# A change to a kernel

A Trainium2 kernel in Tile for eight cores. Each change is traced through the code before it is run; then its result is given, and at the end why.

## The inputs

From the reference program:

~~~python
kernel_name = 'mk_prb_d1_jaxref_r4_10e0ce'
~~~

The reference program's inputs, by name, type and shape, before any split over the cores:

~~~text
L0_attn_x: bfloat16 [2, 2048, 256]
L0_attn_W_in: bfloat16 [256, 1024]
L0_attn_conv_w: bfloat16 [512, 4]
L0_attn_conv_b: bfloat16 [512]
L0_attn_W_x: bfloat16 [512, 96]
L0_attn_W_dt: bfloat16 [64, 512]
L0_attn_b_dt: bfloat16 [512]
L0_attn_A_log: bfloat16 [512, 16]
L0_attn_D: bfloat16 [512]
L0_attn_W_out: bfloat16 [512, 256]
L0_ffn_ln1_g: bfloat16 [256]
L0_ffn_ln1_b: bfloat16 [256]
L0_ffn_ln2_g: bfloat16 [256]
L0_ffn_ln2_b: bfloat16 [256]
L0_ffn_wq: bfloat16 [256, 256]
L0_ffn_bq: bfloat16 [256]
L0_ffn_wk: bfloat16 [256, 256]
L0_ffn_bk: bfloat16 [256]
L0_ffn_wv: bfloat16 [256, 256]
L0_ffn_bv: bfloat16 [256]
L0_ffn_wo: bfloat16 [256, 256]
L0_ffn_bo: bfloat16 [256]
L0_ffn_gate_w: bfloat16 [256, 8]
L0_ffn_gate_b: bfloat16 [8]
L0_ffn_w1: bfloat16 [8, 256, 1024]
L0_ffn_b1: bfloat16 [8, 1024]
L0_ffn_w2: bfloat16 [8, 1024, 256]
L0_ffn_b2: bfloat16 [8, 256]
~~~

## The kernel

This version passes the check below. Parts that the changes do not touch are left out, as marked.

~~~python
from contextlib import ExitStack
import concourse.bass as bass
from concourse import mybir
from concourse.kernels.custom_comms import collective
from concourse.kernels.custom_comms.operand import DstId, remote_transfer
from concourse.kernels.custom_comms.subchip_allgather import NODE, plan
from concourse.libnrt import PhysicalAddress
ACT = mybir.ActivationFunctionType
ALU = mybir.AluOpType
AX = mybir.AxisListType
BF = mybir.dt.bfloat16
F32 = mybir.dt.float32
I32 = mybir.dt.int32
I16 = mybir.dt.int16
U32 = mybir.dt.uint32
EPS = 1e-5
ALPHA2 = 3.75 * 3.75
QUADS = [[0, 1, 2, 3], [4, 5, 6, 7]]
NPRE = 5
NFIX = 9
NBLK = 11
def input_shard_spec():
    return {
        "L0_attn_x": ("core_a", None, None),
        "L0_attn_W_dt": (None, ("core_b", "hbm")),
        "L0_attn_b_dt": (("core_b", "hbm"),),
        "L0_attn_A_log": (("core_b", "hbm"), None),
        "L0_attn_D": (("core_b", "hbm"),),
    }
def kernel(tc, ins, outs):
    nc = tc.nc
    P = {k.replace("L0_attn_", "a_").replace("L0_ffn_", "f_"): v for k, v in ins.items()}
    V, S, G, T, SY = nc.vector, nc.scalar, nc.gpsimd, nc.tensor, nc.sync
    with ExitStack() as es:
        p0 = es.enter_context(tc.tile_pool(name="p0", bufs=1))
        att = es.enter_context(tc.tile_pool(name="att", bufs=1))
        ps = es.enter_context(tc.tile_pool(name="ps", bufs=1, space=bass.MemoryType.PSUM))
        mb = es.enter_context(tc.tile_pool(name="mb", bufs=1))
        st_es = ExitStack()
        st = st_es.enter_context(tc.tile_pool(name="st", bufs=1))
        def SP(nm):
            return ps.tile([128, 2, 512], F32, name=nm, tag="S", bufs=2)
        def MP(shape, dt=F32, nm="m"):
            return ps.tile(shape, dt, name=nm, tag="m", bufs=1)
        def YP(shape, dt=F32, nm="y"):
            return ps.tile(shape, dt, name=nm, tag="y", bufs=2)
# ... lines 47 to 60 left out
        ET = mybir.EngineType
# ... lines 62 to 64 left out
        def wload(nm, src, pool, eng, n):
            t = pool.tile([128, 2, n], BF, name=nm)
            eng.dma_start(out=t[:], in_=src.rearrange("(k p) f -> p k f", p=128))
            return t
        def vecload(nm, src, n, eng, pool=p0):
            tb = pool.tile([128, n], BF, name=nm + "b")
            eng.dma_start(out=tb[:], in_=src[:].rearrange("(k p) -> p k", p=128))
            tf = pool.tile([128, n], F32, name=nm)
            return tb, tf
        wq = wload("wq", P["f_wq"][:, :], st, S, 256)
        wk = wload("wk", P["f_wk"][:, :], st, S, 256)
        epst = p0.tile([128, 1], F32, name="epst")
        V.memset(epst[:], EPS)
        tiny = p0.tile([128, 1], F32, name="tiny")
        V.memset(tiny[:], 1e-6)
        jk = p0.tile([128, 1], F32, name="jk")
        S.activation(jk[:], epst[:], ACT.Sqrt)
        eps2 = p0.tile([128, 1], F32, name="eps2")
        V.memset(eps2[:], EPS * EPS)
        c4 = SY.partition_id() % 4
        xo = p0.tile([128, 4, 256], BF, name="xo")
        SY.dma_start(out=xo[:], in_=x[0, bass.ds(c4 * 512, 512), :].rearrange("(t p) f -> p t f", p=128))
        xh = st.tile([3, 256], BF, name="xh")
        SY.dma_start(out=xh[:], in_=x[0, bass.ds((c4 * 512 + 2045) % 2048, 3), :])
        win = wload("win", P["a_W_in"][:, :], st, SY, 1024)
        cwb = st.tile([128, 2048], BF, name="cwb")
        SY.dma_start(out=cwb[:], in_=P["a_conv_w"][:, :].rearrange("c j -> (c j)").unsqueeze(0).to_broadcast([128, 2048]))
        g1b, g1 = vecload("g1", P["f_ln1_g"], 2, S)
        b1b, b1v = vecload("b1v", P["f_ln1_b"], 2, S)
        bq_pad = p0.tile([128, 4], BF, name="bq_pad")
# ... lines 95 to 98 left out
        wx = st.tile([128, 4, 96], BF, name="wx")
        S.dma_start(out=wx[:], in_=P["a_W_x"][:, :].rearrange("(k p) f -> p k f", p=128))
        wv = wload("wv", P["f_wv"][:, :], st, SY, 256)
        bv_bc = p0.tile([128, 256], BF, name="bv_bc")
        SY.dma_start(out=bv_bc[:], in_=P["f_bv"][:].unsqueeze(0).to_broadcast([128, 256]))
        wdt = st.tile([64, 128], BF, name="wdt")
        SY.dma_start(out=wdt[:], in_=P["a_W_dt"][:, :])
        Dv_b, Dv = vecload("Dv", P["a_D"], 1, SY)
        bdt_b, bdt = vecload("bdt", P["a_b_dt"], 1, SY)
        alog_b = p0.tile([128, 16], BF, name="alog_b")
        SY.dma_start(out=alog_b[:], in_=P["a_A_log"][:, :])
        bo_bc = p0.tile([128, 256], BF, name="bo_bc")
        SY.dma_start(out=bo_bc[:], in_=P["f_bo"][:].unsqueeze(0).to_broadcast([128, 256]))
        wout = p0.tile([128, 4, 256], BF, name="wout")
        wo_pad = p0.tile([128, 4, 256], BF, name="wo_pad")
        gb_bc = p0.tile([128, 8], BF, name="gb_bc")
        gwb = p0.tile([128, 2, 8], BF, name="gwb")
        b1e = p0.tile([128, 1024], BF, name="b1e")
        b2e = p0.tile([128, 256], BF, name="b2e")
        ident = p0.tile([128, 128], BF, name="ident")
        identf = p0.tile([128, 128], F32, name="identf")
        onesf = p0.tile([128, 128], F32, name="onesf")
        onesb = p0.tile([128, 128], BF, name="onesb")
        V.memset(onesb[:], 1.0)
        V.memset(onesf[:], 1.0)
        G.affine_select(out=ident[:], in_=onesb[:], compare_op=ALU.is_equal, fill=0.0, base=0, pattern=[[-1, 128]], channel_multiplier=1)
        av0 = ps.tile([128, 2, 256], F32, name="av0")
        V.memset(av0[:], 0.0)
        wqp = st.tile([128, 2, 4, 128], BF, name="wqp")
        wkp = st.tile([128, 2, 4, 128], BF, name="wkp")
        V.memset(wqp[:], 0.0)
        V.memset(wkp[:], 0.0)
        hm = st.tile([3, 4], F32, name="hm")
        hmo = st.tile([3, 1], F32, name="hmo")
        aux1 = p0.tile([128, 1], F32, name="aux1")
        bmask = st.tile([128, 128], BF, name="bmask")
        self4 = p0.tile([128, 4], F32, name="self4")
        bsum4 = p0.tile([128, 4], BF, name="bsum4")
        xnh = st.tile([128, 256], BF, name="xnh")
        for t_ in (aux1, bmask, self4, bsum4, xnh):
            G.memset(t_[:], 0.0)
        for j in range(4):
            r = slice(32 * j, 32 * j + 32)
            G.memset(aux1[32 * j:32 * j + 1, :], 1.0)
            G.memset(bmask[r, r], ALPHA2)
            G.memset(self4[32 * j:32 * j + 1, j:j + 1], 1.0)
            G.memset(bsum4[r, j:j + 1], 1.0)
        G.memset(hm[:], 1.0)
        G.memset(hm[:, 0:1], 0.0)
        pg4 = G.partition_id() % 4
        G.tensor_copy(hmo[:], hm[:, bass.ds(pg4, 1)])
        wu = ps.tile([128, 2, 128], F32, name="wu", tag="y", bufs=2)
        for i in range(60):
            T.matmul(wu[:, i % 2, :], lhsT=ident[:], rhs=ident[:], start=True, stop=True)
        stt = st.tile([128, 21, 6], F32, name="stt")
        mv = p0.tile([128, 21, 2], F32, name="mv")
        sq2 = st.tile([128, 2, 5], F32, name="sq2")
        rr = p0.tile([128, 2, 5], F32, name="rr")
        nn = p0.tile([128, 2, 5], F32, name="nn")
        G.memset(mv[:, 20, :], 1.0)
        def ln_stats(t, src):
            V.bn_stats(out=stt[:, t, :], in_=src)
            V.bn_aggr(out=mv[:, t, :], in_=stt[:, t, :])
        def rstd(sl):
            S.activation(sq2[:, 0, :], mv[:, sl, 1], ACT.Sqrt, bias=epst[:])
            S.activation(sq2[:, 1, :], mv[:, sl, 1], ACT.Sqrt, bias=eps2[:], scale=1.0 + EPS)
            V.reciprocal(rr[:], sq2[:])
            V.scalar_tensor_tensor(nn[:], mv[:, sl, 0].unsqueeze(1).to_broadcast([128, 2, 5]), -1.0, rr[:], ALU.mult, ALU.mult)
        OWN = slice(16, 21)
        v16 = lambda t, k: t[:, k].rearrange("p g (j c) -> p (g j) c", j=4)[:, :, 1:17]
        for k in range(2):
            V.tensor_scalar(v16(wqp, k), wq[:, k, :].rearrange("p (h d) -> p h d", d=16), 0.25, None, ALU.mult)
# ... lines 171 to 173 left out
        V.bn_stats(out=stt[0:3, 20, :], in_=xh[:])
        for t in range(4):
            V.bn_aggr(out=mv[:, 16 + t, :], in_=stt[:, 16 + t, :])
        V.bn_aggr(out=mv[0:3, 20, :], in_=stt[0:3, 20, :])
# ... lines 178 to 180 left out
        wc = [st.tile([128, 2, 512], BF, name=f"wc{j}") for j in range(4)]
        def wcmul(j, eng):
            cwj = cwb[:].rearrange("p (c j) -> p j c", j=4)[:, j, :]
            eng.tensor_tensor(wc[j][:], win[:, :, 0:512], cwj.unsqueeze(1).to_broadcast([128, 2, 512]), ALU.mult)
        wcmul(2, G)
        wcmul(3, G)
        def bank_bf(tile):
            return tile[:].rearrange("p a b -> p (a b)").bitcast(BF)[:, 0:1024].rearrange("p (k n) -> p k n", k=2)
        hnTo = st.tile([128, 2, 512], BF, name="hnTo")
        xnTo = st.tile([128, 2, 515], BF, name="xnTo")
        tp = bank_bf(SP("tp"))
        hn = st.tile([128, 4, 256], BF, name="hn")
        for i in range(4):
            V.tensor_scalar(hn[:, i, :], xo[:, i, :], rr[:, 1, i:i + 1], nn[:, 1, i:i + 1], ALU.mult, ALU.add)
            for k in range(2):
                T.transpose(tp[:, k, 128 * i:128 * i + 128], hn[:, i, 128 * k:128 * k + 128], ident[:])
        S.activation(hnTo[:, 0, :], tp[:, 0, :], ACT.Identity, bias=b1v[:, 0:1], scale=g1[:, 0:1])
        V.tensor_scalar(hnTo[:, 1, :], tp[:, 1, :], g1[:, 1:2], b1v[:, 1:2], ALU.mult, ALU.add)
        kbias = p0.tile([128, 4], F32, name="kbias")
        kbp = MP([128, 4])
        for g in range(4):
            for k in range(2):
                T.matmul(kbp[:, g:g + 1], lhsT=wkp[:, k, g, :], rhs=b1b[:, k:k + 1], start=(k == 0), stop=(k == 1))
        V.tensor_scalar(kbias[:], kbp[:], -1.0, aux1[:], ALU.mult, ALU.add)
        kv0m = st.tile([128, 1600], BF, name="kv0m")
        k13m = st.tile([128, 1536], BF, name="k13m")
        kv0 = att.tile([128, 4, 1600], BF, name="kv0")
        k13 = att.tile([128, 4, 1536], BF, name="k13")
        vm = kv0m[:, 512:1600].rearrange("p (t h c) -> p t h c", t=4, h=16)
        G.memset(vm[:, :, :, 0:1], 1.0)
        def qk_mm(w, g, tile):
            for k in range(2):
                T.matmul(tile, lhsT=w[:, k, g, :], rhs=hnTo[:, k, :], start=(k == 0), stop=(k == 1))
        k0p = YP([128, 512], nm="kp")
        qk_mm(wkp, 0, k0p[:])
        S.activation(kv0m[:, 0:512], k0p[:], ACT.Identity, bias=kbias[:, 0:1])
        for h in range(2):
            vp = YP([128, 2, 256], nm="vp") if h == 0 else MP([128, 2, 256], nm="vp")
            for i in range(2):
                for k in range(2):
                    T.matmul(vp[:, i, :], lhsT=hnTo[:, k, 256 * h + 128 * i:256 * h + 128 * i + 128], rhs=wv[:, k, :], start=(k == 0), stop=(k == 1))
            V.tensor_tensor(vm[:, 2 * h:2 * h + 2, :, 1:17], vp[:].rearrange("p t (h d) -> p t h d", d=16), bv_bc[:].rearrange("p (h d) -> p h d", d=16).unsqueeze(1).to_broadcast([128, 2, 16, 16]), ALU.add)
        quad_exchange(kv0[:], lambda d: kv0m[:])
        wkg = st.tile([128, 2, 512], BF, name="wkg")
        for k in range(2):
            V.tensor_scalar(wkg[:, k, :], wkp[:, k].rearrange("p g c -> p (g c)"), g1[:, k:k + 1], None, ALU.mult)
        qbias = p0.tile([128, 4], F32, name="qbias")
        V.tensor_scalar(qbias[:], bq_pad[:], 0.25, None, ALU.mult)
        def kslice(g, kt):
            if g == 0:
                return kv0[:, kt // 4, 128 * (kt % 4):128 * (kt % 4) + 128]
            return k13[:, kt // 4, 512 * (g - 1) + 128 * (kt % 4):512 * (g - 1) + 128 * (kt % 4) + 128]
        def vslice(h, kt):
            c = 512 + 272 * (kt % 4) + 17 * h
            return kv0[:, kt // 4, c:c + 17]
        cvh = st.tile([128, 4], F32, name="cvh")
        V.tensor_copy(cvb[:], cvb_b[:])
        V.tensor_scalar(cvh[:], cvb[:], 0.5, None, ALU.mult)
        wxh = st.tile([128, 4, 96], BF, name="wxh")
        V.tensor_scalar(wxh[:], wx[:], 0.5, None, ALU.mult)
        qT0 = st.tile([128, 4, 512], BF, name="qT0")
        qT = [att.tile([128, 512], BF, name=f"qTa{g}") for g in range(4)]
        tq = st.tile([128, 4, 512], BF, name="tq")
        xso = st.tile([128, 4, 512], BF, name="xso")
        reso = st.tile([128, 4, 512], BF, name="reso")
        G.tensor_copy(identf[:], ident[:])
        cp2 = {}
        def conv_own_tokens(c):
            cp2[c] = YP([128, 512], nm="cps")
            cps = cp2[c][:]
            i = 0
            for j in (2, 3, 0, 1):
                for k in range(2):
                    T.matmul(cps, lhsT=wc[j][:, k, 128 * c:128 * c + 128], rhs=xnTo[:, k, j:j + 512], start=(i == 0), stop=(i == 7))
                    i += 1
        def silu_own_tokens(c):
            cps = cp2[c][:]
            t_ = st.tile([128, 512], BF, name="sit", bufs=2)
            S.activation(t_[:], cps, ACT.Tanh, scale=0.5, bias=cvh[:, c:c + 1])
            V.tensor_scalar(t_[:], t_[:], 1.0, None, ALU.add)
            V.scalar_tensor_tensor(xso[:, c, :], cps, cvb[:, c:c + 1], t_[:], ALU.add, ALU.mult)
        def res_own_tokens(c):
            rp_ = YP([128, 512], nm="rps")
            for k in range(2):
                T.matmul(rp_[:], lhsT=win[:, k, 512 + 128 * c:640 + 128 * c], rhs=xnTo[:, k, 3:515], start=(k == 0), stop=(k == 1))
            yield
            t_ = st.tile([128, 512], BF, name="sit", bufs=2)
            S.activation(t_[:], rp_[:], ACT.Tanh, scale=0.5)
            yield
            V.tensor_scalar(t_[:], t_[:], 1.0, None, ALU.add)
            V.tensor_tensor(reso[:, c, :], rp_[:], t_[:], ALU.mult)
        def qvar(g):
            qm = YP([128, 512], nm="qm")
            T.matmul(qm[:], lhsT=mblk[:, g, :], rhs=qT0[:, g, :], start=True, stop=True)
            V.tensor_tensor(tq[:, g, :], qm[:], qT0[:, g, :], ALU.mult)
        def keep_warm(n):
            jt = YP([128, 512], nm="jt")
            for _ in range(n):
                T.matmul(jt[:], lhsT=ident[:], rhs=hnTo[:, 0, :], start=True, stop=True)
        def place_aux(sqt, g, tile_of):
            npad = st.tile([128, 4, 4, 32], BF, name="npad", tag="npad", bufs=4) if tile_of is None else tile_of
            G.memset(npad[:], 0.0)
            V.tensor_scalar(npad[:, :, :, 0], sqt[:, :, 4 * g:4 * g + 4], -1.0, None, ALU.mult)
            pp = MP([128, 512], nm="pp")
            for t in range(4):
                T.matmul(pp[:, 128 * t:128 * t + 128], lhsT=npad[:, t].rearrange("p j c -> p (j c)"), rhs=ident[:], start=True, stop=True)
            V.tensor_tensor(qT[g][:], pp[:], qT0[:, g, :], ALU.add)
        xd_d = nc.dram_tensor("xd_d", [96, 512], BF)
        xg_d = nc.dram_tensor("xg_d", [4, 96, 512], BF)
        oT = att.tile([128, 4, 512], BF, name="oT")
        rlall = p0.tile([128, 4, 16], F32, name="rlall")
        pend = []
        qbd = [att.tile([128, 4, 256], BF, name=f"qbd{i}") for i in range(2)]
        for t_ in qbd:
            G.memset(t_[:], 0.0)
        def spread(s, g):
            for j in range(4):
                V.tensor_copy(qbd[g % 2][32 * j:32 * j + 32, j, :], qT[g][32 * j:32 * j + 32, 256 * s:256 * s + 256])
        def unit_s(s, g, kp):
            out = []
            for pr in range(2):
                sp = SP("sps")
                for i in range(2):
                    T.matmul(sp[:, i, :], lhsT=kslice(g, 2 * kp + i), rhs=qbd[g % 2][:, 2 * pr:2 * pr + 2, :].rearrange("p a t -> p (a t)"), start=True, stop=True)
                pe = att.tile([128, 2, 512], BF, name="pe", bufs=4)
                S.activation(pe[:], sp[:], ACT.Exp)
                out.append(pe)
            pend.append((s, g, kp, out))
            if kp == 2 and (s, g) != (1, 3):
                spread(*((s, g + 1) if g < 3 else (1, 0)))
        def unit_av():
            s, g, kp, pt = pend.pop(0)
            av = av0[:, g % 2, :]
            for i in range(2):
                for j in range(4):
                    T.matmul(av[32 * j:32 * j + 17, :], lhsT=vslice(4 * g + j, 2 * kp + i), rhs=pt[j // 2][:, i, 256 * (j % 2):256 * (j % 2) + 256], start=(kp == 0 and i == 0), stop=(kp == 7 and i == 1))
            if kp == 7:
                norms.append(norm_steps(s, g, av))
        norms = []
        def norm_steps(s, g, av):
            yield
            yield
            yield
            oraw = att.tile([128, 256], F32, name="oraw", bufs=1)
            V.tensor_copy(oraw[:], av)
            yield
            yield
            yield
            lp = MP([128, 2, 4], nm="lp")
            for t in range(2):
                T.matmul(lp[:, t, :], lhsT=oraw[:, 128 * t:128 * t + 128], rhs=self4[:], start=True, stop=True)
            yield 1
            rl = rlall[:, 2 * s:2 * s + 2, 4 * g:4 * g + 4]
            V.reciprocal(rl, lp[:])
            rpad = att.tile([128, 2, 4, 32], F32, name="rpad", bufs=1)
            V.tensor_copy(rpad[:], rl.unsqueeze(3).to_broadcast([128, 2, 4, 32]))
            yield
            yield
            yield
            rp = MP([128, 256], nm="rp")
            for t in range(2):
                T.matmul(rp[:, 128 * t:128 * t + 128], lhsT=rpad[:, t].rearrange("p j c -> p (j c)"), rhs=identf[:], start=True, stop=True)
            yield 1
            V.tensor_tensor(oT[:, g, 256 * s:256 * s + 256], oraw[:], rp[:], ALU.mult)
            yield
        g2b, g2 = vecload("g2", P["f_ln2_g"], 2, SY)
        b2b, b2v = vecload("b2v", P["f_ln2_b"], 2, SY)
        xnb = p0.tile([128, 4, 256], F32, name="xnb")
        utri = p0.tile([128, 128], BF, name="utri")
        nhalf = p0.tile([128, 2], F32, name="nhalf")
        gw2 = p0.tile([128, 2, 8], F32, name="gw2")
        gconst = p0.tile([128, 8], F32, name="gconst")
        iota8 = p0.tile([128, 8], F32, name="iota8")
        iotan = p0.tile([128, 512], I16, name="iotan")
        iotab = p0.tile([128, NBLK], F32, name="iotab")
        iotap = p0.tile([128, NBLK], F32, name="iotap")
        ohz = p0.tile([128, 4, 128], BF, name="ohz")
        def own_residual():
            for t in range(4):
                V.tensor_scalar(xnb[:, t, :], xo[:, t, :], mv[:, 16 + t, 0:1], rr[:, 0, t:t + 1], ALU.subtract, ALU.mult)
            G.tensor_tensor(xnb[:], xnb[:], bo_bc[:].unsqueeze(1).to_broadcast([128, 4, 256]), ALU.add)
        def late_constants():
            yield
            own_residual()
            V.tensor_copy(g2[:], g2b[:])
            V.tensor_copy(b2v[:], b2b[:])
            SY.dma_start(out=wout[:], in_=P["a_W_out"][:, :].rearrange("(k p) f -> p k f", p=128))
            G.memset(wo_pad[:], 0.0)
            for j in range(4):
                SY.dma_start(out=wo_pad[32 * j + 1:32 * j + 17, :, :], in_=P["f_wo"][:, :].rearrange("(g j d) n -> j d g n", g=4, j=4)[j])
            SY.dma_start(out=gb_bc[:], in_=P["f_gate_b"][:].unsqueeze(0).to_broadcast([128, 8]))
            SY.dma_start(out=gwb[:], in_=P["f_gate_w"][:, :].rearrange("(k p) e -> p k e", p=128))
            G.memset(b1e[:], 0.0)
# ... lines 374 to 378 left out
            gwf = st.tile([128, 2, 8], F32, name="gwf")
            b2bc = st.tile([128, 2, 128], F32, name="b2bc")
            V.tensor_copy(gwf[:], gwb[:])
            for k in range(2):
                V.tensor_scalar(gw2[:, k, :], gwf[:, k, :], g2[:, k:k + 1], None, ALU.mult)
                V.tensor_scalar(b2bc[:, k, :], onesf[:], b2v[:, k:k + 1], None, ALU.mult)
            yield
            gcp = MP([128, 8])
            for k in range(2):
                T.matmul(gcp[:], lhsT=b2bc[:, k, :], rhs=gwf[:, k, :], start=(k == 0), stop=(k == 1))
            V.tensor_tensor(gconst[:], gcp[:], gb_bc[:], ALU.add)
            G.iota(iota8[:], pattern=[[1, 8]], base=0, channel_multiplier=0, allow_small_or_imprecise_dtypes=True)
            G.iota(iotan[:], pattern=[[1, 512]], base=0, channel_multiplier=0, allow_small_or_imprecise_dtypes=True)
            G.iota(iotab[:], pattern=[[1, NBLK]], base=0, channel_multiplier=0, allow_small_or_imprecise_dtypes=True)
            G.iota(iotap[:], pattern=[[128, NBLK]], base=0, channel_multiplier=1, allow_small_or_imprecise_dtypes=True)
            G.memset(ohz[:], 0.0)
            yield
        units = [(s, g, kp) for s in range(2) for g in range(4) for kp in range(8)]
        qs = SP("qps")
        qpt = [qs[:, 0, :], qs[:, 1, :], YP([128, 512], nm="qp")[:], YP([128, 512], nm="qp")[:]]
        for g in range(4):
            qk_mm(wqp, g, qpt[g])
        for g in range(4):
            S.activation(qT0[:, g, :], qpt[g], ACT.Identity, bias=qbias[:, g:g + 1])
        mps = MP([128, 4, 128])
        for g in range(4):
            for k in range(2):
                T.matmul(mps[:, g, :], lhsT=wkg[:, k, 128 * g:128 * (g + 1)], rhs=wkg[:, k, 128 * g:128 * (g + 1)], start=(k == 0), stop=(k == 1))
        mblk = st.tile([128, 4, 128], BF, name="mblk")
        V.tensor_tensor(mblk[:], mps[:], bmask[:].unsqueeze(1).to_broadcast([128, 4, 128]), ALU.mult)
        tpo = bank_bf(SP("tpo"))
        xn = st.tile([128, 4, 256], BF, name="xn")
# ... lines 411 to 415 left out
        V.tensor_tensor(nn[0:3, 0, 4:5], nn[0:3, 0, 4:5], hmo[:], ALU.mult)
        V.tensor_scalar(xnh[0:3, :], xh[:], rr[0:3, 0, 4:5], nn[0:3, 0, 4:5], ALU.mult, ALU.add)
        tph = MP([128, 2, 128], BF, nm="tph")
        for k in range(2):
            T.transpose(tph[:, k, :], xnh[:, 128 * k:128 * k + 128], ident[:])
        V.tensor_copy(xnTo[:, :, 0:3], tph[:, :, 0:3])
        V.tensor_copy(xnTo[:, :, 3:515], tpo[:, :, :])
# ... lines 423 to 425 left out
        for g in range(4):
            qvar(g)
        k3p = MP([128, 512], nm="kp")
        qk_mm(wkp, 3, k3p[:])
        kpt = [ks[:, 0, :], ks[:, 1, :], k3p[:]]
        for g in range(1, 4):
            S.activation(k13m[:, 512 * g - 512:512 * g], kpt[g - 1], ACT.Identity, bias=kbias[:, g:g + 1])
        vps = MP([128, 4, 16], nm="vps")
        for t in range(4):
            for g in range(4):
                T.matmul(vps[:, t, 4 * g:4 * g + 4], lhsT=tq[:, g, 128 * t:128 * t + 128], rhs=bsum4[:], start=True, stop=True)
        sq = st.tile([128, 4, 16], F32, name="sq")
        S.activation(sq[:], vps[:], ACT.Sqrt, bias=tiny[:])
        quad_exchange(k13[:], lambda d: k13m[:])
        keep_warm(4)
        place_aux(sq, 0, None)
        spread(0, 0)
        keep_warm(5)
        unit_s(*units[0])
        wcmul(0, V)
        wcmul(1, V)
        place_aux(sq, 1, None)
        conv_own_tokens(0)
        unit_s(*units[1])
        unit_av()
        conv_own_tokens(1)
        silu_own_tokens(0)
# ... lines 453 to 466 left out
        unit_av()
        xdp = MP([96, 512])
        for c in range(4):
            T.matmul(xdp[:], lhsT=wxh[:, c, :], rhs=xso[:, c, :], start=(c == 0), stop=(c == 3))
        xd = st.tile([96, 512], BF, name="xd")
        V.tensor_copy(xd[:], xdp[:])
        SY.dma_start(out=xd_d[:, :], in_=xd[:])
        xs = p0.tile([128, 4, 512], BF, name="xs")
        sres = p0.tile([128, 4, 512], BF, name="sres")
        collective(tc, "AllGather", ALU.bypass, QUADS, [xd_d[:, :]], [xg_d[:, :, :]])
        quad_exchange(xs[:], lambda d: xso[:, d, :])
        for d_, s_ in ((Dv, Dv_b), (bdt, bdt_b)):
            V.tensor_copy(d_[:], s_[:])
        Dvh = p0.tile([128, 1], F32, name="Dvh")
        V.tensor_scalar(Dvh[:], Dv[:], 0.5, None, ALU.mult)
        An = p0.tile([128, 16], F32, name="An")
        S.activation(An[:], alog_b[:], ACT.Exp)
        V.tensor_scalar(An[:], An[:], -1.0, None, ALU.mult)
        for _ in late_constants():
            pass
        m1.close()
        dt = p0.tile([128, 2048], F32, name="dt")
        dtx = p0.tile([128, 2048], BF, name="dtx")
        def dt_front():
            dtr = st.tile([64, 4, 512], BF, name="dtr")
            SY.dma_start(out=dtr[:], in_=xg_d[:, 0:64, :].rearrange("r p t -> p r t"))
            for q in range(4):
                dps = YP([128, 512], nm="dps")
                T.matmul(dps[:], lhsT=wdt[:], rhs=dtr[:, q, :], start=True, stop=True)
                if q % 2:
                    yield
                    S.activation(dt[:, 512 * q - 512:512 * q], dprev[:], ACT.Softplus, bias=bdt[:])
                    S.activation(dt[:, 512 * q:512 * q + 512], dps[:], ACT.Softplus, bias=bdt[:])
                dprev = dps
        def dtx_half(cp):
            V.scalar_tensor_tensor(dtx[:, 1024 * cp:1024 * cp + 1024], dt[:, 1024 * cp:1024 * cp + 1024], 0.5, xs[:, 2 * cp:2 * cp + 2, :].rearrange("p a t -> p (a t)"), ALU.mult, ALU.mult)
        carry = p0.tile([128, 16], F32, name="carry")
        ypt = {}
        MB = {}
        def m_l(c, n):
            bct = [mb.tile([128, 1024], BF, name=f"bc{b}", bufs=(2, 3)[b]) for b in range(2)]
            MB[(c, n)] = bct
            for b in range(2):
                SY.dma_start(out=bct[b][:].rearrange("p (r t) -> p r t", r=2), in_=xg_d[2 * c:2 * c + 2, 64 + 16 * b + n, :].unsqueeze(0).to_broadcast([128, 2, 512]))
        def m_a(c, n):
            sl = slice(1024 * c, 1024 * c + 1024)
            bct = MB[(c, n)]
            dA = mb.tile([128, 1024], F32, name="dA", bufs=2)
            S.activation(dA[:], dt[:, sl], ACT.Exp, scale=An[:, n:n + 1])
            dB = mb.tile([128, 1024], BF, name="dB", bufs=2)
            G.tensor_tensor(dB[:], dtx[:, sl], bct[0][:], ALU.mult)
            MB[(c, n)] = (bct, dA, dB)
        def m_b(c, n):
            bct, dA, dB = MB[(c, n)]
            hh = mb.tile([128, 1024], BF, name="hh", bufs=2)
            V.tensor_tensor_scan(hh[:], dA[:], dB[:], 0.0 if c == 0 else carry[:, n:n + 1], ALU.mult, ALU.add)
            if c < 1:
                G.tensor_copy(carry[:, n:n + 1], hh[:, 1023:1024])
            hc = mb.tile([128, 1024], BF, name="hc", bufs=3)
            (G if n % 4 == 3 else V).tensor_tensor(hc[:], hh[:], bct[1][:], ALU.mult)
            MB[(c, n)] = hc
        def m_c(c, n):
            if n == 0:
                ypt[c] = [YP([128, 512], nm="yps") for _ in range(2)]
            hc = MB.pop((c, n))
            for h in range(2):
                T.matmul(ypt[c][h][:], lhsT=ident[:], rhs=hc[:, 512 * h:512 * h + 512], start=(n == 0), stop=(n == 15))
            if n == 15:
                for h in range(2):
                    q = 2 * c + h
                    yt = mb.tile([128, 512], BF, name="yt", tag="yt", bufs=1)
                    V.scalar_tensor_tensor(yt[:], xs[:, q, :], Dvh[:], ypt[c][h][:], ALU.mult, ALU.add)
                    V.scalar_tensor_tensor(sres[:, q, :], yt[:], 0.5, sres[:, q, :], ALU.mult, ALU.mult)
        ACC = [xnb[:, 2 * s:2 * s + 2, :] for s in range(2)]
        D = {}
        def TP(s, shape, dt=F32, nm="tpm"):
            if s == 0:
                return MP(shape, dt, nm=nm)
            return ps.tile(shape, dt, name=nm, tag="S", bufs=2)
        def warm(s, n):
            if s == 1:
                for _ in range(n):
                    T.matmul(av0[:, 0, :], lhsT=ident[:], rhs=oT[:, 0, 0:256], start=True, stop=True)
        def pre(s):
            x1 = mm.tile([128, 2, 256], F32, name="x1", bufs=1)
            z = mm.tile([128, 2, 256], F32, name="z", bufs=1)
            zT = mm.tile([128, 2, 256], F32, name="zT", bufs=1)
            sto = mm.tile([128, 2, 6], F32, name="sto")
            mvo = mm.tile([128, 2, 2], F32, name="mvo")
# ... lines 556 to 565 left out
            r2 = mm.tile([128, 2], F32, name="r2")
            V.tensor_scalar(r2[:], mvo[:, :, 1], EPS, None, ALU.add)
            G.tensor_tensor(r2[:], r2[:], nhalf[:], ALU.pow)
            for _ in range(6):
                yield
            for t in range(2):
                V.tensor_scalar(z[:, t, :], x1[:, t, :], mvo[:, t, 0:1], r2[:, t:t + 1], ALU.subtract, ALU.mult)
                G.tensor_copy(zb[:, 2 * s + t, :], z[:, t, :])
            for _ in range(5):
                yield
            ztp = TP(s, [128, 2, 256], nm="ztp")
            for t in range(2):
                for k in range(2):
                    T.transpose(ztp[:, k, 128 * t:128 * t + 128], z[:, t, 128 * k:128 * k + 128], identf[:])
            warm(s, 4)
            yield 1
            V.tensor_copy(zT[:], ztp[:])
            xr = ACC[s]
            G.tensor_tensor(xr, x1[:], xo[:, 2 * s:2 * s + 2, :], ALU.add)
            for _ in range(5):
                yield
            lgp = TP(s, [128, 2, 8], nm="lgp")
            for t in range(2):
                for k in range(2):
                    T.matmul(lgp[:, t, :], lhsT=zT[:, k, 128 * t:128 * t + 128], rhs=gw2[:, k, :], start=(k == 0), stop=(k == 1))
            warm(s, 8)
            yield 1
            lg = mm.tile([128, 2, 8], F32, name="lg")
            V.tensor_tensor(lg[:], lgp[:], gconst[:].unsqueeze(1).to_broadcast([128, 2, 8]), ALU.add)
            mx8 = mm.tile([128, 2, 8], F32, name="mx8")
            ix8 = mm.tile([128, 2, 8], U32, name="ix8")
# ... lines 597 to 599 left out
            idxf = mm.tile([128, 2], F32, name="idxf")
            V.tensor_copy(idxf[:], ix8[:, :, 0])
            oh = ohz[:, 2 * s:2 * s + 2, 0:8]
            V.tensor_tensor(oh, iota8[:].unsqueeze(1).to_broadcast([128, 2, 8]), idxf[:].unsqueeze(2).to_broadcast([128, 2, 8]), ALU.is_equal)
            yield
        CH = ((0, 512), (512, 512), (1024, 128), (1152, 256))
        def route():
            rkp = TP(1, [128, 5, 8], nm="rkp")
            for t in range(4):
                for u in range(t):
                    T.matmul(rkp[:, t, :], lhsT=onesb[:], rhs=ohz[:, u, 0:8], start=(u == 0), stop=False)
                T.matmul(rkp[:, t, :], lhsT=utri[:], rhs=ohz[:, t, 0:8], start=(t == 0), stop=True)
            for u in range(4):
                T.matmul(rkp[:, 4, :], lhsT=onesb[:], rhs=ohz[:, u, 0:8], start=(u == 0), stop=(u == 3))
            warm(1, 20)
            rk = mm.tile([128, 5, 8], F32, name="rk")
            V.tensor_copy(rk[:], rkp[:])
            ni = mm.tile([128, 8], I32, name="ni")
            V.tensor_scalar(ni[:], rk[:, 4, :], 127.0, None, ALU.add)
            V.tensor_single_scalar(ni[:], ni[:], 7, ALU.arith_shift_right)
            nb = mm.tile([128, 8], F32, name="nb")
            V.tensor_copy(nb[:], ni[:])
            ex = mm.tile([128, 8], F32, name="ex")
            V.tensor_tensor_scan(ex[:], onesf[:, 0:8], nb[:], 0.0, ALU.mult, ALU.add)
            V.tensor_tensor(ex[:], ex[:], nb[:], ALU.subtract)
            cmp = mm.tile([128, NBLK, 8], F32, name="cmp")
            V.tensor_tensor(cmp[:], iotab[:].unsqueeze(2).to_broadcast([128, NBLK, 8]), ex[:].unsqueeze(1).to_broadcast([128, NBLK, 8]), ALU.is_ge)
            eb = mm.tile([128, NBLK], F32, name="eb")
            V.tensor_reduce(eb[:], cmp[:], AX.X, ALU.add)
            V.tensor_scalar(eb[:], eb[:], -1.0, None, ALU.add)
            ebi = mm.tile([128, NBLK], I32, name="ebi")
            V.tensor_copy(ebi[:], eb[:])
            eoh = mm.tile([128, NBLK], BF, name="eoh")
            V.tensor_scalar(eoh[:], eb[:], iotap[:, 0:1], None, ALU.is_equal)
            ereg = {}
            def experts(a, b):
                _, r = nc.values_load_multi_w_load_instructions(ebi[0:1, a:b], engines=[ET.PE], min_val=0, max_val=7)
                ereg.update(zip(range(a, b), r))
            D[5] = experts
            warm(1, 12)
            experts(0, 2)
            pa = mm.tile([128, 4, 8], F32, name="pa")
            V.scalar_tensor_tensor(pa[:], ex[:].unsqueeze(1).to_broadcast([128, 4, 8]), 128.0, rk[:, 0:4, :], ALU.mult, ALU.add)
            V.tensor_tensor(pa[:], pa[:], ohz[:, :, 0:8], ALU.mult)
            pos = OUT["pos"]
            V.tensor_reduce(pos[:, 0, :], pa[:], AX.X, ALU.add)
            for c in range(1, 4):
                V.tensor_scalar(pos[:, c, :], pos[:, 0, :], -float(CH[c][0]), None, ALU.add)
            bp = MP([128, 8, NBLK], nm="bp")
            for f in range(8):
                T.matmul(bp[:, f, :], lhsT=b1e[:, 128 * f:128 * f + 128], rhs=eoh[:], start=True, stop=True)
            blkb = OUT["blkb"]
            V.tensor_copy(blkb[:], bp[:])
            XT = OUT["XT"]
            D[0] = (ereg, blkb, XT, pos)
            over = mm.tile([128, 1], F32, name="over")
            V.tensor_tensor(over[:], ex[:, 7:8], nb[:, 7:8], ALU.add)
            D[4] = over
        def select(c):
            o, w = CH[c]
            pos = D[0][3]
            pds = [att.tile([128, 2, w], BF, name="pd", tag="pe", bufs=4) for _ in range(2)]
            for t in range(4):
                V.tensor_scalar(pds[t // 2][:, t % 2, :], iotan[:, 0:w], pos[:, c, t:t + 1], None, ALU.is_equal)
            return pds
        def gather_mm(dst, k, pds, t, w):
            T.matmul(dst, lhsT=zb[:, t, 128 * k:128 * k + 128], rhs=pds[t // 2][:, t % 2, 0:w], start=(t == 0), stop=(t == 3))
        def gather_out(k, c, src):
            o, w = CH[c]
            S.activation(D[0][2][:, k, o:o + w], src, ACT.Identity, scale=g2[:, k:k + 1], bias=b2v[:, k:k + 1])
        def gather(c):
            o, w = CH[c]
            pds = select(c)
            xp = SP("xp")
            for k in range(2):
                for t in range(4):
                    gather_mm(xp[:, k, 0:w], k, pds, t, w)
            gather_out(0, c, xp[:, 0, 0:w])
            V.tensor_scalar(D[0][2][:, 1, o:o + w], xp[:, 1, 0:w], g2[:, 1:2], b2v[:, 1:2], ALU.mult, ALU.add)
        def side_groups():
            groups = []
            pos = D[0][3]
            dg = mm.tile([128, 4, 128], F32, name="dg", tag="zT", bufs=1)
            for t in range(4):
                G.tensor_scalar(dg[:, t, :], identf[:], pos[:, 0, t:t + 1], 1.0, ALU.mult, ALU.mult)
            posb = mm.tile([128, 512], F32, name="posb", tag="z", bufs=1)
            D[1] = posb
            pds1 = select(1)
            hold = {}
            def new(nm):
                def f():
                    hold["t"] = MP([128, 512], nm=nm)
                return f
            for k in range(2):
                groups.append((new("xpk"), [lambda t=t, k=k: gather_mm(hold["t"][:], k, pds1, t, 512) for t in range(4)], lambda k=k: gather_out(k, 1, hold["t"][:])))
            groups.append((new("pbp"), [lambda t=t: T.matmul(hold["t"][:, 128 * t:128 * t + 128], lhsT=onesf[:], rhs=dg[:, t, :], start=True, stop=True) for t in range(4)], lambda: S.activation(posb[:], hold["t"][:], ACT.Copy)))
            groups.append((new("ohp"), [lambda t=t: T.matmul(hold["t"][:, 128 * t:128 * t + 128], lhsT=ohz[:, t, :], rhs=ident[:], start=True, stop=True) for t in range(4)], lambda: S.activation(OUT["ohT"][:], hold["t"][:], ACT.Copy)))
            def c2_new():
                hold["p2"] = select(2)
                hold["t"] = MP([128, 512], nm="xp2")
            def c2_out():
                for k in range(2):
                    gather_out(k, 2, hold["t"][:, 128 * k:128 * k + 128])
            groups.append((c2_new, [lambda t=t, k=k: gather_mm(hold["t"][:, 128 * k:128 * k + 128], k, hold["p2"], t, 128) for k in range(2) for t in range(4)], c2_out))
            for sl in range(2):
                def wmm(sl, t, c):
                    tt = 2 * sl + t
                    T.matmul(hold["t"][:, 256 * t:256 * t + 256], lhsT=yo[:, c, 128 * tt:128 * tt + 128], rhs=wout[:, c, :], start=(c == 0), stop=(c == 3))
                groups.append((new("yw"), [lambda sl=sl, t=t, c=c: wmm(sl, t, c) for t in range(2) for c in range(4)],
                               lambda sl=sl: V.tensor_tensor(ACC[sl], hold["t"][:].rearrange("p (t f) -> p t f", t=2), ACC[sl], ALU.add)))
            for sl in range(2):
                def emm(sl, t, q):
                    tsl = slice(256 * sl + 128 * t, 256 * sl + 128 * t + 128)
                    dst = hold["t"][:, 256 * t:256 * t + 256]
                    if q < 0:
                        T.matmul(dst, lhsT=OUT["ohT"][:, tsl], rhs=b2e[:], start=True, stop=False)
                    else:
                        T.matmul(dst, lhsT=OUT["PT"][q][:, tsl], rhs=OUT["ysb"][:, q, :], start=False, stop=(q == NPRE - 1))
                groups.append((new("ep"), [lambda sl=sl, t=t, q=q: emm(sl, t, q) for t in range(2) for q in range(-1, NPRE)],
                               lambda sl=sl: V.tensor_tensor(ACC[sl], hold["t"][:].rearrange("p (t f) -> p t f", t=2), ACC[sl], ALU.add)))
            return groups
        def place_rows(q):
            V.tensor_scalar(OUT["PT"][q], D[1][:], iotap[:, q:q + 1], None, ALU.is_equal)
        def moe(blocks, groups):
            ereg, blkb, XT, pos = D[0]
            ysb = OUT["ysb"]
            rows = list(range(NBLK)) if groups else []
            def up(b):
                mp = SP("mp")
                alloc, mms, evac = groups.pop(0) if groups else (None, [], None)
                mms = list(mms)
                if alloc:
                    alloc()
                for i in range(16):
                    f, k = i // 2, i % 2
                    T.matmul(mp[:, f // 4, 128 * (f % 4):128 * (f % 4) + 128], lhsT=w1[:, bass.ds(ereg[b], 1), k, 128 * f:128 * f + 128].rearrange("p a f -> p (a f)"), rhs=XT[:, k, 128 * b:128 * b + 128], start=(k == 0), stop=(k == 1))
                    if k and mms:
                        mms.pop(0)()
                        if len(mms) > 7 - f:
                            mms.pop(0)()
                if evac:
                    evac()
                mid = mb.tile([128, 8, 128], BF, name="mid", tag="hh", bufs=2)
                V.tensor_tensor(mid[:], mp[:].rearrange("p h (f c) -> p (h f) c", f=4), blkb[:, :, b].unsqueeze(2).to_broadcast([128, 8, 128]), ALU.add)
                S.activation(mid[:], mid[:], ACT.Relu)
                return mid
            def down(b, mid):
                yp = YP([128, 256], nm="ypy")
                for f in range(8):
                    T.matmul(yp[:], lhsT=mid[:, f, :], rhs=w2[:, bass.ds(ereg[b], 1), f, :].rearrange("p a f -> p (a f)"), start=(f == 0), stop=(f == 7))
                V.tensor_copy(ysb[:, b, :], yp[:])
            prev = None
            for i, b in enumerate(blocks):
                cur = up(b)
                if b == 1:
                    D[5](5, NBLK)
                if prev is not None:
                    down(*prev)
                if i >= 3:
                    for _ in range(3):
                        if rows:
                            place_rows(rows.pop(0))
                prev = (b, cur)
            down(*prev)
            for alloc, mms, evac in groups:
                alloc()
                for f in mms:
                    f()
                evac()
        def finish(t):
            ysb, PT = OUT["ysb"], OUT["PT"]
            tsl = slice(128 * t, 128 * t + 128)
            fp = TP(1, [128, 256], nm="fp")
            for q in range(NPRE, NBLK):
                T.matmul(fp[:], lhsT=PT[q][:, tsl], rhs=ysb[:, q, :], start=(q == NPRE), stop=(q == NBLK - 1))
            oo = OUT["oo"][t]
            V.tensor_tensor(oo[:], fp[:], ACC[t // 2][:, t % 2, :], ALU.add)
        def send(oos):
            with tc.collective(replica_groups=[list(range(8))], shared_outs=evs, sems=4) as cc:
                for t in range(4):
                    cc.remote_dma_broadcast_einops(evs[t], oos[t][:], remote_sem=cc.sems[t], repeat="R p f -> S p R f")
                for t in range(4):
                    cc.wait_inc(cc.sems[t], 16, acquire=[evs[t]])
                    SY.dma_start(out=outs[0][:, :, :].rearrange("b (c t p) f -> t p (b c) f", c=4, t=4)[t], in_=evs[t])
        def redo_with_max():
# ... lines 785 to 788 left out
            for g in range(4):
                mx = mm.tile([128, 4, 4], F32, name="mx", bufs=2)
                for sl in range(2):
                    spread(sl, g)
                    for j in range(4):
                        for t in range(2):
                            mr = mm.tile([128, 4], F32, name="mr", bufs=2)
                            for r in range(4):
                                sp = MP([128, 512], nm="mxp")
                                T.matmul(sp[:], lhsT=qbd[g % 2][:, j, 128 * t:128 * t + 128], rhs=kv0[:, r, 0:512] if g == 0 else k13[:, r, 512 * g - 512:512 * g], start=True, stop=True)
                                V.tensor_reduce(mr[:, r:r + 1], sp[:], AX.X, ALU.max)
                            V.tensor_reduce(mx[:, 2 * sl + t, j:j + 1], mr[:], AX.X, ALU.max)
                npad = att.tile([128, 4, 4, 32], BF, name="npadm", tag="pe", bufs=4)
                G.memset(npad[:], 0.0)
                V.tensor_scalar(npad[:, :, :, 0], mx[:], -1.0, None, ALU.mult)
                pp = MP([128, 512], nm="ppm")
                for t in range(4):
                    T.matmul(pp[:, 128 * t:128 * t + 128], lhsT=npad[:, t].rearrange("p j c -> p (j c)"), rhs=ident[:], start=True, stop=True)
# ... lines 807 to 814 left out
        def front():
            for q in range(4):
                yield from res_own_tokens(q)
            quad_exchange(sres[:], lambda d: reso[:, d, :])
            yield
            yield from dt_front()
            dtx_half(0)
            yield
            dtx_half(1)
            yield
            ready.append(1)
# ... lines 826 to 828 left out
        def mstep():
            i = mi[0]
            if i < 32:
                m_l(*mu[i])
            if 1 <= i < 33:
                m_a(*mu[i - 1])
            if 2 <= i < 34:
                m_b(*mu[i - 2])
            if 4 <= i < 36:
                m_c(*mu[i - 4])
            mi[0] += 1
# ... lines 840 to 846 left out
        END = object()
# ... lines 848 to 876 left out
        for u in range(6, 64):
# ... lines 878 to 881 left out
            for _ in range(2):
                if fr is not None and next(fr, END) is END:
                    fr = None
                    st_es.close()
                    wp = es.enter_context(tc.tile_pool(name="wp", bufs=1))
                    mm = es.enter_context(tc.tile_pool(name="mm", bufs=1))
                    w1 = wp.tile([128, 8, 2, 1024], BF, name="w1")
                    w2 = wp.tile([128, 8, 8, 256], BF, name="w2")
                    wl = list(range(8))
                    zb = mm.tile([128, 4, 256], BF, name="zb")
# ... lines 892 to 910 left out
        yo = dt[:, 0:1024].bitcast(BF).rearrange("p (c t) -> p c t", c=4)
        quad_exchange(yo, lambda d: sres[:, d, :])
        OUT = {"ohT": mm.tile([128, 512], BF, name="ohT"), "ysb": mm.tile([128, NBLK, 256], BF, name="ysb"),
               "pos": mm.tile([128, 4, 4], F32, name="pos"), "blkb": mm.tile([128, 8, NBLK], F32, name="blkb"), "XT": mm.tile([128, 2, 128 * NBLK], BF, name="XT")}
        pt4 = [mb.tile([128, 4, 512], BF, name="PTa", tag="dA", bufs=2) for _ in range(2)]
        pt2 = [mb.tile([128, 2, 512], BF, name="PTb", tag="hc", bufs=3) for _ in range(2)]
        OUT["PT"] = [pt4[q // 4][:, q % 4, :] for q in range(8)] + [pt2[(q - 8) // 2][:, q % 2, :] for q in range(8, NBLK)]
        OUT["oo"] = [mm.tile([128, 256], BF, name="oo", bufs=4) for _ in range(4)]
        for _ in pre(1):
            pass
        rng = mm.tile([128, 64], F32, name="rng")
# ... lines 922 to 924 left out
        cnt = mm.tile([128, 1], F32, name="cnt")
# ... lines 926 to 928 left out
        bad = mm.tile([128, 1], I32, name="bad")
# ... lines 930 to 933 left out
        extra = mm.tile([128, 1], I32, name="extra")
# ... lines 935 to 964 left out
~~~

## The check

Each version is built for the chip and then run in the instruction-level simulator with its race detector on. The run must end, and the outputs must be finite and agree with the reference within bounds. A version can fail by a data race, a semaphore race, a deadlock, NaN or inf, wrong values, a read of memory that it has not written, or a refusal by the build. The simulator fills memory that was never written with NaN and refuses most reads of bytes that still belong to an earlier tile. Tile gives a tile its slot at its first write; tiles of one tag take their slots in the order in which the code first writes them, while other ready work may be reordered; a deadlock over slots is found when the kernel is built.

## Change 1, to the kernel above

~~~diff
--- before.py
+++ after.py
@@ -133,9 +133,10 @@
         aux1 = p0.tile([128, 1], F32, name="aux1")
         bmask = st.tile([128, 128], BF, name="bmask")
         self4 = p0.tile([128, 4], F32, name="self4")
+        sel = p0.tile([128, 128], F32, name="sel")
         bsum4 = p0.tile([128, 4], BF, name="bsum4")
         xnh = st.tile([128, 256], BF, name="xnh")
-        for t_ in (aux1, bmask, self4, bsum4, xnh):
+        for t_ in (aux1, bmask, self4, sel, bsum4, xnh):
             G.memset(t_[:], 0.0)
         for j in range(4):
             r = slice(32 * j, 32 * j + 32)
@@ -143,6 +144,7 @@
             G.memset(bmask[r, r], ALPHA2)
             G.memset(self4[32 * j:32 * j + 1, j:j + 1], 1.0)
             G.memset(bsum4[r, j:j + 1], 1.0)
+            G.memset(sel[32 * j:32 * j + 1, r], 1.0)
         G.memset(hm[:], 1.0)
         G.memset(hm[:, 0:1], 0.0)
         pg4 = G.partition_id() % 4
@@ -194,6 +196,7 @@
             V.tensor_scalar(hn[:, i, :], xo[:, i, :], rr[:, 1, i:i + 1], nn[:, 1, i:i + 1], ALU.mult, ALU.add)
             for k in range(2):
                 T.transpose(tp[:, k, 128 * i:128 * i + 128], hn[:, i, 128 * k:128 * k + 128], ident[:])
+        wcmul(0, V)
         S.activation(hnTo[:, 0, :], tp[:, 0, :], ACT.Identity, bias=b1v[:, 0:1], scale=g1[:, 0:1])
         V.tensor_scalar(hnTo[:, 1, :], tp[:, 1, :], g1[:, 1:2], b1v[:, 1:2], ALU.mult, ALU.add)
         kbias = p0.tile([128, 4], F32, name="kbias")
@@ -238,6 +241,7 @@
         V.tensor_scalar(cvh[:], cvb[:], 0.5, None, ALU.mult)
         wxh = st.tile([128, 4, 96], BF, name="wxh")
         V.tensor_scalar(wxh[:], wx[:], 0.5, None, ALU.mult)
+        wcmul(1, V)
         qT0 = st.tile([128, 4, 512], BF, name="qT0")
         qT = [att.tile([128, 512], BF, name=f"qTa{g}") for g in range(4)]
         tq = st.tile([128, 4, 512], BF, name="tq")
@@ -289,6 +293,7 @@
         xg_d = nc.dram_tensor("xg_d", [4, 96, 512], BF)
         oT = att.tile([128, 4, 512], BF, name="oT")
         rlall = p0.tile([128, 4, 16], F32, name="rlall")
+        rbc = att.tile([128, 256], F32, name="rbc")
         pend = []
         qbd = [att.tile([128, 4, 256], BF, name=f"qbd{i}") for i in range(2)]
         for t_ in qbd:
@@ -326,22 +331,18 @@
             yield
             yield
             yield
+            lb = MP([128, 256], nm="lb")
+            T.matmul(lb[:], lhsT=sel[:], rhs=oraw[:], start=True, stop=True)
+            yield 1
+            V.reciprocal(rbc[:, 0:256], lb[:])
+            V.tensor_tensor(oT[:, g, 256 * s:256 * s + 256], oraw[:], rbc[:, 0:256], ALU.mult)
+            yield
+            yield
             lp = MP([128, 2, 4], nm="lp")
             for t in range(2):
                 T.matmul(lp[:, t, :], lhsT=oraw[:, 128 * t:128 * t + 128], rhs=self4[:], start=True, stop=True)
             yield 1
-            rl = rlall[:, 2 * s:2 * s + 2, 4 * g:4 * g + 4]
-            V.reciprocal(rl, lp[:])
-            rpad = att.tile([128, 2, 4, 32], F32, name="rpad", bufs=1)
-            V.tensor_copy(rpad[:], rl.unsqueeze(3).to_broadcast([128, 2, 4, 32]))
-            yield
-            yield
-            yield
-            rp = MP([128, 256], nm="rp")
-            for t in range(2):
-                T.matmul(rp[:, 128 * t:128 * t + 128], lhsT=rpad[:, t].rearrange("p j c -> p (j c)"), rhs=identf[:], start=True, stop=True)
-            yield 1
-            V.tensor_tensor(oT[:, g, 256 * s:256 * s + 256], oraw[:], rp[:], ALU.mult)
+            V.tensor_copy(rlall[:, 2 * s:2 * s + 2, 4 * g:4 * g + 4], lp[:])
             yield
         g2b, g2 = vecload("g2", P["f_ln2_g"], 2, SY)
         b2b, b2v = vecload("b2v", P["f_ln2_b"], 2, SY)
@@ -442,8 +443,6 @@
         spread(0, 0)
         keep_warm(5)
         unit_s(*units[0])
-        wcmul(0, V)
-        wcmul(1, V)
         place_aux(sq, 1, None)
         conv_own_tokens(0)
         unit_s(*units[1])
@@ -611,7 +610,8 @@
                 T.matmul(rkp[:, t, :], lhsT=utri[:], rhs=ohz[:, t, 0:8], start=(t == 0), stop=True)
             for u in range(4):
                 T.matmul(rkp[:, 4, :], lhsT=onesb[:], rhs=ohz[:, u, 0:8], start=(u == 0), stop=(u == 3))
-            warm(1, 20)
+            yr = scan_rows()
+            next(yr)
             rk = mm.tile([128, 5, 8], F32, name="rk")
             V.tensor_copy(rk[:], rkp[:])
             ni = mm.tile([128, 8], I32, name="ni")
@@ -636,8 +636,11 @@
                 _, r = nc.values_load_multi_w_load_instructions(ebi[0:1, a:b], engines=[ET.PE], min_val=0, max_val=7)
                 ereg.update(zip(range(a, b), r))
             D[5] = experts
-            warm(1, 12)
+            next(yr)
+            warm(1, 4)
             experts(0, 2)
+            warm(1, 6)
+            D[6] = yr
             pa = mm.tile([128, 4, 8], F32, name="pa")
             V.scalar_tensor_tensor(pa[:], ex[:].unsqueeze(1).to_broadcast([128, 4, 8]), 128.0, rk[:, 0:4, :], ALU.mult, ALU.add)
             V.tensor_tensor(pa[:], pa[:], ohz[:, :, 0:8], ALU.mult)
@@ -676,6 +679,17 @@
                     gather_mm(xp[:, k, 0:w], k, pds, t, w)
             gather_out(0, c, xp[:, 0, 0:w])
             V.tensor_scalar(D[0][2][:, 1, o:o + w], xp[:, 1, 0:w], g2[:, 1:2], b2v[:, 1:2], ALU.mult, ALU.add)
+        def scan_rows():
+            yw = [YP([128, 512], nm="yw") for _ in range(2)]
+            for sl in range(2):
+                for t in range(2):
+                    for c in range(4):
+                        tt = 2 * sl + t
+                        T.matmul(yw[sl][:, 256 * t:256 * t + 256], lhsT=yo[:, c, 128 * tt:128 * tt + 128], rhs=wout[:, c, :], start=(c == 0), stop=(c == 3))
+                yield
+            for sl in range(2):
+                V.tensor_tensor(ACC[sl], yw[sl][:].rearrange("p (t f) -> p t f", t=2), ACC[sl], ALU.add)
+            yield
         def side_groups():
             groups = []
             pos = D[0][3]
@@ -701,12 +715,6 @@
                 for k in range(2):
                     gather_out(k, 2, hold["t"][:, 128 * k:128 * k + 128])
             groups.append((c2_new, [lambda t=t, k=k: gather_mm(hold["t"][:, 128 * k:128 * k + 128], k, hold["p2"], t, 128) for k in range(2) for t in range(4)], c2_out))
-            for sl in range(2):
-                def wmm(sl, t, c):
-                    tt = 2 * sl + t
-                    T.matmul(hold["t"][:, 256 * t:256 * t + 256], lhsT=yo[:, c, 128 * tt:128 * tt + 128], rhs=wout[:, c, :], start=(c == 0), stop=(c == 3))
-                groups.append((new("yw"), [lambda sl=sl, t=t, c=c: wmm(sl, t, c) for t in range(2) for c in range(4)],
-                               lambda sl=sl: V.tensor_tensor(ACC[sl], hold["t"][:].rearrange("p (t f) -> p t f", t=2), ACC[sl], ALU.add)))
             for sl in range(2):
                 def emm(sl, t, q):
                     tsl = slice(256 * sl + 128 * t, 256 * sl + 128 * t + 128)
@@ -753,6 +761,7 @@
                 cur = up(b)
                 if b == 1:
                     D[5](5, NBLK)
+                    next(D[6])
                 if prev is not None:
                     down(*prev)
                 if i >= 3:
~~~

### Trace

1. The diff, hunk by hunk.
 - `sel`, [128,128] F32 in p0 (512 B per partition): zeroed, then ones at row 32j, columns 32j to 32j+31.
 - `wcmul(0, V)` moves to just after the hn transposes, and `wcmul(1, V)` to after `wxh`. Both touch `wc0`/`wc1` in st and read `win` and `cwb`.
 - `rbc`, [128,256] F32 in att (1024 B). `norm_steps` now makes `lb` (tag m), a reciprocal into `rbc`, the `oT` write, then `lp` (tag m) and a copy into `rlall`. `rpad` (1024 B) and `rp` go.
 - `route`: `scan_rows()` is advanced twice and kept in `D[6]`; the warm counts change.
 - `scan_rows`: two YP tiles (tag y), 16 matmuls over `yo` and `wout`, two adds into `ACC`.
 - `side_groups`: the two "yw" groups are removed.
 - `moe`: `next(D[6])` at b == 1.

2. Is `sel` legal and written before its first read? `G.memset(sel[32 * j:32 * j + 1, r], 1.0)` starts at partitions 0, 32, 64 and 96, follows the zero fill in code order, and Tile orders the overlap. lhsT is F32 [128,128], rhs is `oraw` F32 [128,256], and the output is 1 KiB of one PSUM bank. The result is lb[32j+i, t] = oraw[32j, t], the sum from the ones column `vm[:, :, :, 0:1]`. Rows 32j+17 to 32j+31 of `oraw` come from `V.memset(av0[:], 0.0)`, so they are 0 times a finite reciprocal. The values match the old path.

3. Do `lb` and `lp` contend for the single m slot? `lb` is written, `yield 1`, then read by `V.reciprocal(rbc[:, 0:256], lb[:])`, which is its only reader. `lp` follows two yields later and is read right after its own `yield 1`. This keeps the old shape of write, `yield 1`, read, twice. Yields fall from 12 to 11, and the last read of `oraw` moves from after 11 yields to after 9, so its single slot is freed earlier. `pump` is left out.

4. `rlall` now holds the sum where it held the reciprocal. Its readers, around `rng` and `bad`, are not printed, so whether their bounds suit a sum cannot be settled. Nothing rests on it here.

5. Moved `wcmul` calls: `win` and `cwb` are loaded, and `wc` created, above both new places. `conv_own_tokens(0)`, the first reader of `wc[0]` and `wc[1]`, comes later. VectorE waits for two DMAs that depend on nothing of its own, so no cycle arises.

6. Space at the wp/mm peak, in bytes per partition from printed tiles. att: 12800 + 12288 + 4096 + 4096 + 4096 + 8192 + 1024 + 1024 = 47616. mb: 4096 + 6144 + 8192 + 4096 + 4096 + 6144 + 1024 = 33792. wp: 65536. p0: about 39600. mm: about 24600. The sum is about 211100 of about 208 KiB. `rbc` replaces `rpad` byte for byte, so growth is the 512 of `sel`, which fits by this estimate. Unprinted tiles keep the total from being exact.

7. PSUM slots: S takes 4 banks, m 1, y 2 and av0 1, which makes 8. Could the two `yw` tiles starve tag y? They are first written in `route`. The next printed user of y is `ypy` in `down`. At i = 0 `prev` is None. At i = 1 `up(1)` runs, `next(D[6])` emits both reads of `yw`, and only then does `down(0)` write `ypy`. Three advances meet three yields, so no StopIteration. Within one `yw` bank the t = 0 group ends before the t = 1 group starts, so the bit clearing the Trainium skill describes for the first matmul of a group does not harm a finished sum.

8. `yo` and `wout`: `yo` is bound and filled by `quad_exchange` before `OUT`, and `route` needs `OUT["pos"]`, so the closure resolves. The `ACC` adds stay after the write in `pre` and before `finish`.

9. What does removing two groups do to the rest? `up` takes `groups.pop(0)` once per block. Old list: xpk, xpk, pbp, ohp, c2, yw, yw, ep, ep, which is 9 groups and matches NFIX = 9. New list: xpk, xpk, pbp, ohp, c2, ep, ep. The ep groups move from blocks 7 and 8 to blocks 5 and 6.

10. What does ep read? `emm` runs q from -1 to NPRE - 1 = 4 with `rhs=OUT["ysb"][:, q, :]` and `lhsT=OUT["PT"][q][:, tsl]`. On the printed lines, `ysb` rows are written only by `V.tensor_copy(ysb[:, b, :], yp[:])` in `down`, which trails `up` by one block.
 - i = 0: `up(0)`, no down.
 - i = 1: `up(1)`, `down(0)`.
 - i = 3: `up(3)`, `down(2)`, rows 0-2 placed.
 - i = 4: `up(4)` with c2, `down(3)`, rows 3-5 placed.
 - i = 5: `up(5)` pops the first ep, and only afterwards comes `down(4)`.
 PT[0..4] are ready by i = 5, but only `ysb` rows 0 to 3 are.

11. Are the ep matmuls really traced inside `up(5)`? There are 12 of them. At f = 0 one is popped, leaving 11, and 11 > 7 pops another; by f = 7 the list is empty. `evac()` then adds the result to `ACC[0]`, all before `down(4)`. So `T.matmul(dst, lhsT=OUT["PT"][4]..., rhs=OUT["ysb"][:, 4, :])` precedes the write in program order. Tile records a later write against that read, not a dependency of the read on it.

12. Could the unprinted call of `moe` avoid this, for instance with five blocks and the ep groups in the tail? `place_rows` runs three rows per block from i = 3, and `finish` reads PT up to row 10. Eleven rows need i = 3 to 6, so the call with groups has at least 7 blocks, and a call without groups places none. The sixth block then takes ep after four downs, while five rows are needed, whatever the block order. In the old version ep at i = 7 followed `down(6)`, which covered row 4.

13. What lies in `ysb[:, 4, :]` then? `ysb` is a fresh mm tile, in space opened after `st_es.close()`. No printed line fills row 4 earlier. An unprinted fill of the whole tile would turn the fault into finite wrong values; a fill of only the conditional rows 9 and 10 would not reach row 4.

14. Weighing: `sel`, `norm_steps`, the `wcmul` moves and the y slots hold on the printed lines. The early ep group is a certain read of `ysb` row 4 before its write, on every schedule, since the order is fixed in the code. The forecast is a read of memory not yet written under that tile, with wrong values as the less likely form.

Verdict before the run: it reads memory that it has not written, or goes out of bounds (chance of passing: 4 in 100).

### Result

The version read memory that it had not written, or went out of bounds.

~~~text
concourse.bass_interp.WorkerFailure: Worker process crashed during simulation: 1 (exit code 1), 2 (exit code 1), 3 (exit code 1), 4 (exit code 1), 5 (exit code 1), 6 (exit code 1), 7 (exit code 1), 8 (exit code 1)
Worker 1 raised RuntimeError: Attempt to read data for sbuf tensor ysb_5636 (id: 473) accessed memory that's uninitialized
(The other workers' errors are in this exception's `raised`, and on stderr.)
~~~

## Trying a fix

Steps 9 to 11 found it: the `ysb_5636` of the message is the `ysb` whose row 4 `emm` reads before `down(4)`. Two empty entries in the places of the removed "yw" groups restore the old blocks for "ep" and leave `scan_rows` in `route`.

~~~diff
--- before.py
+++ after.py
@@ -716,4 +716,6 @@
                     gather_out(k, 2, hold["t"][:, 128 * k:128 * k + 128])
             groups.append((c2_new, [lambda t=t, k=k: gather_mm(hold["t"][:, 128 * k:128 * k + 128], k, hold["p2"], t, 128) for k in range(2) for t in range(4)], c2_out))
+            for _ in range(2):
+                groups.append((None, [], None))
             for sl in range(2):
                 def emm(sl, t, q):
~~~

The first ep group is popped at i = 7, after `down` has run for the blocks of i = 0 to 5, so rows 0 to 4 are written if the blocks run in order. `up` accepts an entry of None, and both are popped by i = 6, before the tail loop that calls `alloc()`. No tile is added. What remains is the left-out use of `rlall`, which now holds sums and could send the kernel down another path. Chance of passing: 87 in 100.

The patched version passed the check.

The pass confirms that two empty entries cure the order: the first "ep" group again follows the write of `ysb` row 4. The patched version was not run on a chip. Nothing of the change is given up; `scan_rows` stays in `route`. `up(5)` and `up(6)` carry no side group. By the printed order, a single empty entry would also put "ep" after `down(4)`; no run tested that.

## Why change 1 failed

The rule comes from the code: a group's place in `groups` is its schedule, since `up` takes one entry per block and `down` trails it by one. In straight code without a manual dependency, Tile makes a read wait for a write only if that write is traced before it. Before the change, the two "yw" groups held the places that kept "ep" behind the row it reads; nothing else did. A chip would be harmed too: the matmul is issued before the copy that fills the row, so old SBUF bytes would enter `ACC[0]` (not run).

The trace in hindsight. Steps 9 to 11 decided it. One clause of step 12 is false: in the old version the first ep group, at i = 7, followed `down(5)`, not `down(6)`, because `down(6)` is traced after `up(7)`; row 4 was covered all the same, so the forecast does not change. The other counts hold on recount: 12 yields before and 11 after in `norm_steps`, 8 PSUM banks, 12 ep matmuls used up by f = 7. Step 12 inferred the block count from `place_rows`, since the call of `moe` is left out. Step 13 left an unprinted fill of `ysb` open; the message rules out one covering what was read. The message names the tile and no row: that the row is 4 follows from the printed order, if the blocks run in order. Step 4 left the readers of `rlall` open and step 6 an inexact space sum. The patched version keeps both changes and passes, so neither fails this check.

To carry over. When entries are removed from, added to or moved in a list that a loop consumes one per iteration, recount the iteration at which each later entry now runs, and check that everything it reads has been written by then.
